# A change to a kernel

A Trainium2 kernel in Tile for eight cores. Each change is traced through the code before it is run; then its result is given, and at the end why.

## The inputs

From the reference program:

~~~python
kernel_name = 'mk_adj_resnorm_d2_adj_512_242202'
~~~

The reference program's inputs, by name, type and shape, before any split over the cores:

~~~text
x: bfloat16 [4096, 512]
adj: bfloat16 [4096, 4096]
L0_gnn_weight: bfloat16 [512, 512]
L0_gnn_linear_i: bfloat16 [1, 8, 64]
L0_gnn_linear_j: bfloat16 [1, 8, 64]
L1_gnn_Wks: bfloat16 [8, 512, 64]
L1_gnn_Wqs: bfloat16 [8, 512, 64]
L1_gnn_Wvs: bfloat16 [8, 512, 64]
L1_gnn_Wo: bfloat16 [8, 64, 512]
~~~

## The kernel

This version passes the check below. Parts that the changes do not touch are left out, as marked.

~~~python
import concourse.bass as bass
from concourse import mybir
from concourse.masks import make_identity
from contextlib import ExitStack
A = mybir.AluOpType
F = mybir.ActivationFunctionType
AX = mybir.AxisListType
ET = mybir.EngineType
bf = mybir.dt.bfloat16
f32 = mybir.dt.float32
SAFE_A = 20.0
SAFE_N = 600.0
TRIP_N = 590.0
BIG = float(2.0 ** 100)
CH0 = 4
BK = 2048
def input_shard_spec():
    s = ("core_a", "core_b", "hbm")
    return {"x": (s, None), "adj": (s, None)}
def kernel(tc, ins, outs):
    nc = tc.nc
    x, adj, out = ins["x"], ins["adj"], outs[0]
    W = ins["L0_gnn_weight"]
# ... lines 24 to 30 left out
    with ctx:
# ... lines 32 to 34 left out
        psm = ctx.enter_context(tc.psum_pool(name="psm", bufs=1))
        def ps0(shape, dt, name):
            return psm.tile(shape, dt, name=name, tag="p0", bufs=8, offset=0)
        def ps(shape, dt, name):
            return psm.tile(shape, dt, name=name, tag="ps", bufs=3, offset=5 * BK)
        def psd(shape, dt, name):
            return psm.tile(shape, dt, name=name, tag="pm", bufs=2, offset=6 * BK)
        def psd3(shape, dt, name):
            return psm.tile(shape, dt, name=name, tag="pm3", bufs=3, offset=5 * BK)
        nc.scalar.preload_act_table_set("natural_log_exp_and_others")
        xs = const.tile([128, 4, 512], bf, name="xs")
        nc.sync.dma_start(out=xs[:], in_=x.rearrange("(t p) f -> p t f", p=128))
        Ws = const.tile([128, 4, 512], bf, name="Ws", tag="Ws")
        nc.scalar.dma_start(out=Ws[:], in_=W.rearrange("(k p) f -> p k f", p=128))
        lrow = const.tile([8, 128], bf, name="lrow")
        nc.scalar.dma_start(out=lrow[0:4, :], in_=li.rearrange("a h o -> (a h o)").rearrange("(c p) -> c p", p=128))
        nc.scalar.dma_start(out=lrow[4:8, :], in_=lj.rearrange("a h o -> (a h o)").rearrange("(c p) -> c p", p=128))
        adg = const.tile([128, 4], bf, name="adg")
# ... lines 53 to 56 left out
        adr = [big.tile([128, 4, 8, 256], bf, name=f"adr{c}", tag="akt", bufs=2) for c in range(2)]
        def load_adj(c):
            for it in range(4):
                nc.sync.dma_start(out=adr[c][:, it], in_=adj[it * 128:(it + 1) * 128, :].rearrange("p (r q) -> p r q", r=8)[:, :, c * 256:(c + 1) * 256])
        load_adj(0)
        ident = const.tile([128, 128], bf, name="ident")
# ... lines 63 to 66 left out
        neye = const.tile([128, 128], bf, name="neye")
        nc.vector.tensor_scalar(out=neye[:], in0=ident[:], scalar1=-1.0, scalar2=1.0, op0=A.mult, op1=A.add)
        bigI = const.tile([128, 128], bf, name="bigI")
        nc.vector.tensor_scalar(out=bigI[:], in0=ident[:], scalar1=BIG, scalar2=None, op0=A.mult)
        sel8 = const.tile([8, 8, 128], bf, name="sel8", tag="sm")
        nc.vector.tensor_copy(sel8[:], ident[0:8, 0:8].unsqueeze(2).to_broadcast([8, 8, 128]))
        sel2f = const.tile([128, 2], bf, name="sel2f")
# ... lines 74 to 76 left out
        ones = const.tile([128, 1], bf, name="ones")
        nc.vector.memset(ones[:], 1.0)
        epst = const.tile([128, 1], f32, name="epst")
        nc.vector.memset(epst[:], 1e-5)
        bias01 = const.tile([128, 1], f32, name="bias01")
        nc.vector.memset(bias01[:], 0.01)
        one1 = const.tile([128, 1], f32, name="one1")
        nc.vector.memset(one1[:], 1.0)
        bd = const.tile([128, 4, 16], bf, name="bd")
        nc.vector.memset(bd[:], 0.0)
        MT = [const.tile([128, 8, 512], bf, name=f"MT{t}") for t in range(4)]
        x1 = const.tile([128, 4, 512], f32, name="x1")
        wk = const.tile([128, 4, 8, 64], bf, name="wk")
        wq = const.tile([128, 4, 8, 64], bf, name="wq")
        wv = const.tile([128, 4, 8, 64], bf, name="wv")
        VPo = [const.tile([128, 528], bf, name=f"VPo{t}", tag="o1", bufs=4) for t in range(4)]
        VPd = [const.tile([128, 8, 65], bf, name=f"VPd{t}", tag="o2", bufs=4) for t in range(4)]
        VF = [const.tile([128, 8, 2, 65], bf, name=f"VF{t}", tag="vf", bufs=4) for t in range(4)]
        cf = [const.tile([128, 8, 8], f32, name=f"cf{t}") for t in range(4)]
        ncf = [const.tile([128, 8, 2], f32, name=f"ncf{t}") for t in range(4)]
        rsum = const.tile([128, 4, 2], f32, name="rsum")
        emp = const.tile([128, 4], f32, name="emp")
        blk = const.tile([128, 128], bf, name="blk")
# ... lines 100 to 102 left out
        flg = const.tile([1, 1], mybir.dt.int32, name="flg")
        bads = const.tile([128, 5], f32, name="bads")
        flo = const.tile([128, 8], bf, name="flo")
        nc.gpsimd.memset(flo[:], 0.0)
        fla = const.tile([128, 8, 8], bf, name="fla")
        vpd = nc.dram_tensor("v0_all", [4, 128, 8, 528], bf)
        mone = const.tile([128, 1], f32, name="mone")
        nc.vector.memset(mone[:], -1.0)
        xsm32 = const.tile([128, 68], f32, name="xsm")
        xsm = xsm32[:].bitcast(bf)
        xsa = const.tile([128, 8, 68], f32, name="xsa")
        xT = wrk.tile([128, 4, 512], bf, name="xT", tag="U")
        wl = const.tile([128, 4, 16], bf, name="wl")
        GB = big.tile([128, 8, 512], bf, name="GB", tag="geo", bufs=1)
        VP = [big.tile([128, 8, 528], bf, name=f"VP{t}", tag="vv", bufs=4) for t in range(4)]
        def rstd_of(mv):
            t = wrk.tile([128, 1], f32, name="lnv")
            nc.scalar.activation(t[:], mv[:, 1:2], F.Ln, bias=epst[:])
            r = wrk.tile([128, 1], f32, name="rstd")
            nc.scalar.activation(r[:], t[:], F.Exp, scale=-0.5)
            return r
        with tc.manual_schedule(engines={ET.PE, ET.DVE, ET.Activation}):
# ... lines 125 to 129 left out
            WT = wrk.tile([128, 4, 512], bf, name="WT", tag="U")
# ... lines 131 to 153 left out
            ee4 = wrk.tile([128, 4, 8], bf, name="ee4")
            cc4 = wrk.tile([128, 4, 8], bf, name="cc4")
            gg4 = wrk.tile([128, 4, 8], bf, name="gg4")
            uub4 = wrk.tile([128, 4, 8], bf, name="uub4")
            gT = wrk.tile([8, 512], bf, name="gT", tag="b1", bufs=4)
            def own_a():
                ap = ps0([128, 64], f32, "aps")
                for t in range(4):
                    for kt in range(4):
                        nc.tensor.matmul(ap[:, t * 16:(t + 1) * 16], xT[:, kt, t * 128:(t + 1) * 128], wl[:, kt, :], start=(kt == 0), stop=(kt == 3))
                ac = wrk.tile([128, 4, 16], f32, name="ac")
                nc.vector.tensor_scalar(out=ac[:].rearrange("p t c -> p (t c)"), in0=ap[:], scalar1=SAFE_A, scalar2=-SAFE_A, op0=A.min, op1=A.max)
                nc.scalar.activation(ee4[:], ac[:, :, 8:16], F.Exp)
                nc.scalar.activation(gg4[:], ac[:, :, 0:8], F.Exp, scale=0.8)
                nc.scalar.activation(cc4[:], ac[:, :, 8:16], F.Exp, scale=-0.8)
                nc.scalar.copy(xsm32[:, 4:68], ap[:])
            def own_mm(t):
                wpt[t] = ps0([128, 512], f32, "wps")
                for kt in range(4):
                    nc.tensor.matmul(wpt[t][:], xT[:, kt, t * 128:(t + 1) * 128], Ws[:, kt, :], start=(kt == 0), stop=(kt == 3))
            def own_val(t):
                v = VPo[t][:, 0:520].rearrange("p (h o) -> p h o", h=8)
                nc.vector.tensor_tensor(out=v[:, :, 0:64], in0=wpt[t][:].rearrange("p (h o) -> p h o", h=8), in1=ee4[:, t, :].unsqueeze(2).to_broadcast([128, 8, 64]), op=A.mult)
                nc.scalar.copy(v[:, :, 64:65], ee4[:, t, :].unsqueeze(2))
                nc.scalar.copy(VPo[t][:, 520:528], cc4[:, t, :])
            def own_u():
                uu = wrk.tile([128, 4, 8], f32, name="uu")
                nc.vector.tensor_tensor(out=uu[:], in0=gg4[:], in1=cc4[:], op=A.max)
                nc.vector.tensor_tensor(out=uub4[:], in0=uu[:], in1=adg[:].unsqueeze(2).to_broadcast([128, 4, 8]), op=A.mult)
            def own_g():
                gps = ps0([8, 512], bf, "gps")
                for t in range(4):
                    nc.tensor.transpose(gps[:, t * 128:(t + 1) * 128], gg4[:, t, :], ident[:])
                nc.vector.tensor_copy(gT[:], gps[:])
            def own_diag(t):
                nc.gpsimd.tensor_tensor(out=VPd[t][:], in0=VPo[t][:, 0:520].rearrange("p (h o) -> p h o", h=8), in1=uub4[:, t, :].unsqueeze(2).to_broadcast([128, 8, 65]), op=A.mult)
            def bcast_g(h, cp):
                gb = ps0([128, 512], f32, "gb")
                nc.tensor.matmul(gb[:], sel8[:, h, :], gT[:], start=True, stop=True)
                cp(GB[:, h, :], gb[:])
            def diag_zero(eng, pid, c):
                for it in range(4):
                    if it // 2 == c:
                        d = adr[c][:, it, bass.ds(pid, 1), (it % 2) * 128:(it % 2) * 128 + 128].squeeze(1)
                        eng.tensor_tensor(out=d, in0=d, in1=neye[:], op=A.mult)
            for it in range(4):
                if it == 0:
                    diag_zero(nc.gpsimd, pidp, 0)
                nc.gpsimd.tensor_scalar(out=adr[0][:, it], in0=adr[0][:, it], scalar1=-1.0, scalar2=1.0, op0=A.add, op1=A.mult)
            va_, sa_ = nc.vector.tensor_copy, nc.scalar.copy
            own_a()
            own_g()
# ... lines 206 to 210 left out
            own_mm(2)
            bcast_g(2, va_)
            bcast_g(3, sa_)
            own_val(2)
            own_mm(3)
            bcast_g(6, va_)
            bcast_g(7, sa_)
            own_val(3)
            bcast_g(4, sa_)
            bcast_g(5, va_)
            own_u()
            xps = ps0([128, 4], f32, "xps")
# ... lines 223 to 237 left out
        accA = [psm.tile([128, 512], f32, name=f"accA{i}", offset=i * BK) for i in range(4)]
        accB = psm.tile([128, 512], f32, name="accB", offset=4 * BK)
# ... lines 240 to 243 left out
        def mask_tiles(t, r0):
            tp = ps([128, 2, 512], bf, "tpm")
            for rr in range(2):
                for i in range(4):
                    nc.tensor.transpose(tp[:, rr, i * 128:(i + 1) * 128], adr[t // 2][:, i, r0 + rr, (t % 2) * 128:(t % 2) * 128 + 128], ident[:])
            nc.scalar.activation(MT[t][:, r0:r0 + 2, :], tp[:], F.Identity, bias=one1[:])
        def coef(t):
            nc.vector.tensor_copy(cf[t][:], VP[t][:, :, 520:528])
            nc.vector.tensor_scalar(out=ncf[t][:], in0=cf[t][:, :, CH0:CH0 + 2], scalar1=-1.0, scalar2=None, op0=A.mult)
        def vfac(t, q):
            vv = VP[t][:, :, CH0 * 65:(CH0 + 2) * 65].rearrange("p r (h o) -> p r h o", h=2)
            nc.gpsimd.tensor_tensor(out=VF[t][:, :, q, :], in0=vv[:, :, q, :], in1=VP[t][:, :, 520 + CH0 + q:521 + CH0 + q].to_broadcast([128, 8, 65]), op=A.mult)
        slots = {}
        hold = {}
        Us = {}
        def weights_c(n):
            t, r = n // 8, n % 8
            Wc = wrk.tile([128, 2, 512], bf, name="Wc", tag="Wc", bufs=3)
            for q, h in enumerate(chs):
                sc = ps([128, 512], f32, "sc")
                nc.tensor.matmul(sc[:], ident[:], GB[:, h, :], start=True, stop=False, skip_group_check=True)
                for i in range(4):
                    nc.tensor.matmul(sc[:, i * 128:(i + 1) * 128], adr[t // 2][:, i, r, (t % 2) * 128:(t % 2) * 128 + 128], bigI[:], start=False, stop=(i == 3), skip_group_check=True)
                nc.scalar.activation(Wc[:, q, :], sc[:], F.Relu, bias=ncf[t][:, r, q:q + 1])
                slots[n, h] = Wc[:, q, :]
        def weights_u(n):
            t, r = n // 8, n % 8
            Up = wrk.tile([128, 2, 512], bf, name="Up", tag="Up")
            for q in range(2):
                nc.vector.tensor_scalar(out=Up[:, q, :], in0=GB[:, ahs[q], :], scalar1=cf[t][:, r, ahs[q]:ahs[q] + 1], scalar2=None, op0=A.max)
            Wp = wrk.tile([128, 2, 512], bf, name="Wp", tag="Wp", bufs=3)
            nc.gpsimd.tensor_tensor(out=Wp[:], in0=Up[:], in1=MT[t][:, r, :].unsqueeze(1).to_broadcast([128, 2, 512]), op=A.mult)
            U = Us[n] = wrk.tile([128, 4, 512], bf, name="U", tag="U")
            for q in range(2, na):
                nc.vector.tensor_scalar(out=U[:, q - 2, :], in0=GB[:, ahs[q], :], scalar1=cf[t][:, r, ahs[q]:ahs[q] + 1], scalar2=None, op0=A.max)
            for q in range(2):
                slots[n, ahs[q]] = Wp[:, q, :]
        def weights_d(n):
            t, r = n // 8, n % 8
            U = Us.pop(n)
            Wd = wrk.tile([128, 4, 512], bf, name="Wd", tag="Wd")
            nc.vector.tensor_tensor(out=Wd[:, 0:na - 2, :], in0=U[:, 0:na - 2, :], in1=MT[t][:, r, :].unsqueeze(1).to_broadcast([128, na - 2, 512]), op=A.mult)
            for q in range(2, na):
                slots[n, ahs[q]] = Wd[:, q - 2, :]
        def av0(n, hs):
            t, r = n // 8, n % 8
            for h in hs:
                for i in range(4):
                    dst = accA[i][:, h * 65:(h + 1) * 65] if h < 7 else accB[:, i * 65:(i + 1) * 65]
                    nc.tensor.matmul(dst, slots[n, h][:, i * 128:(i + 1) * 128], VP[t][:, r, h * 65:(h + 1) * 65], start=(n == 0 and h == 7 and i == 0), stop=False, skip_group_check=True)
        def av0f(n):
            t, r = n // 8, n % 8
            for i in range(4):
                nc.tensor.matmul(accA[i][:, CH0 * 65:(CH0 + nC) * 65], MT[t][:, r, i * 128:(i + 1) * 128], VF[t][:, r, 0:nC, :], start=(n == 0), stop=False, skip_group_check=True)
        def adj1_prep(it):
            v = adr[1][:, it].rearrange("p r q -> p (r q)")
            nc.scalar.activation(v, v, F.Identity, bias=mone[:], accum_out=rsum[:, it, 1:2])
        def adj0_sum(it):
            v = adr[0][:, it].rearrange("p r q -> p (r q)")
            nc.scalar.activation(v, v, F.Identity, accum_out=rsum[:, it, 0:1])
        def load_w1():
            for d, sname in ((wk, Wks), (wq, Wqs), (wv, Wvs)):
                nc.vector.tensor_copy(d[:, :, 0, 0:1].squeeze(2), VP[3][:, 0, 520:524])
                for k in range(4):
                    nc.sync.dma_start(out=d[:, k], in_=sname[:, k * 128:(k + 1) * 128, :].rearrange("h p o -> p h o"))
        def mean_wh():
            xsf = wrk.tile([128, 8], f32, name="xsf")
            nc.vector.tensor_reduce(out=xsf[:], in_=xsa[:].bitcast(bf)[:, :, 0:8].rearrange("p r c -> p c r"), axis=AX.X, op=A.add)
            xsv = wrk.tile([128, 4], f32, name="xsv")
            nc.vector.tensor_tensor(out=xsv[:], in0=xsf[:, 0:4], in1=xsf[:, 4:8], op=A.add)
            xh = wrk.tile([128, 2, 4], bf, name="xh")
            nc.vector.tensor_scalar(out=xh[:, 0, :], in0=xsv[:], scalar1=1.0 / 4096, scalar2=None, op0=A.mult)
            nc.vector.scalar_tensor_tensor(out=xh[:, 1, :], in0=xsv[:], scalar=1.0 / 4096, in1=xh[:, 0, :], op0=A.mult, op1=A.subtract)
            xw = hold["xw"] = wrk.tile([128, 8, 128], bf, name="xw", tag="y", bufs=5)
            nc.vector.tensor_copy(xw[:], xh[:].rearrange("p a b -> p (a b)").unsqueeze(2).to_broadcast([128, 8, 128]))
        def mean_mm(s):
            mps = ps([128, 512], f32, "mps")
            for k in range(4):
                nc.tensor.matmul(mps[:], hold["xw"][:, s * 4 + k, :], Ws[:, k, :], start=(k == 0), stop=(k == 3))
            if s == 0:
                hold["meanB"] = const.tile([128, 512], f32, name="meanB", tag="sm")
                nc.scalar.copy(hold["meanB"][:], mps[:])
            else:
                nc.vector.tensor_tensor(out=hold["meanB"][:], in0=hold["meanB"][:], in1=mps[:], op=A.add)
        def empties():
            nc.vector.tensor_tensor(out=emp[:], in0=rsum[:, :, 0], in1=rsum[:, :, 1], op=A.add)
            nc.vector.tensor_tensor(out=emp[:], in0=emp[:], in1=adg[:], op=A.add)
            nc.vector.tensor_scalar(out=emp[:], in0=emp[:], scalar1=-4096.0, scalar2=None, op0=A.is_equal)
        def add_mean(i):
            me = wrk.tile([128, 512], bf, name="me", tag="b1", bufs=4)
            nc.scalar.activation(me[:], hold['meanB'][:], F.Identity, scale=emp[:, i:i + 1])
            nc.gpsimd.tensor_tensor(out=xs[:, i, :], in0=me[:], in1=xs[:, i, :], op=A.add)
# ... lines 336 to 342 left out
        for n in range(32):
# ... lines 344 to 375 left out
            if n == 23:
                wo = const.tile([128, 4, 512], bf, name="wo", tag="Ws")
# ... lines 378 to 390 left out
        dm2 = psm.tile([128, 512], f32, name="dm2", offset=7 * BK)
        def warm(k):
            for _ in range(k):
                nc.tensor.matmul(dm2[:], ident[:], MT[3][:, 7, :], start=True, stop=True)
        KT = [big.tile([128, 2, 8, 512], bf, name=f"KT{t}", tag="akt", bufs=2) for t in range(2)]
        VV = [big.tile([128, 8, 528], bf, name=f"VV{t}", tag="vv", bufs=4) for t in range(4)]
        KTo = [const.tile([128, 4, 128], bf, name=f"KTo{t}", tag="o1", bufs=4) for t in range(4)]
        QV = [const.tile([128, 1032], bf, name=f"QV{t}", tag="vf", bufs=4) for t in range(4)]
        VVo = [QV[t][:, 0:520] for t in range(4)]
        QT = [QV[t][:, 520:1032].rearrange("p (a b) -> p a b", a=4) for t in range(4)]
        VVd = [const.tile([128, 520], bf, name=f"VVd{t}", tag="o2", bufs=4) for t in range(4)]
        den = wrk.tile([128, 4, 8], f32, name="den")
        rd = wrk.tile([128, 4, 8], f32, name="rd")
        def dens(i):
            nc.vector.tensor_scalar(out=den[:, i, 0:7], in0=accA[i][:, 0:455].rearrange("p (h o) -> p h o", h=7)[:, :, 64:65].squeeze(2), scalar1=1e-30, scalar2=None, op0=A.max)
# ... lines 406 to 411 left out
        KR = wrk.tile([128, 4, 512], bf, name="KR", tag="U")
        QR = wrk.tile([128, 4, 512], bf, name="QR", tag="U")
        warm(13)
        X1T = wrk.tile([128, 4, 4, 128], bf, name="X1T", tag="Wd")
        y1s = [wrk.tile([128, 8, 64], f32, name="y1", tag="y", bufs=5) for i in range(4)]
        mvs = [wrk.tile([128, 2], f32, name=f"mv{i}") for i in range(4)]
        rss = [None] * 4
        x1bs = [None] * 4
        def stage_7(i):
            nc.scalar.activation(y1s[i][:, 7, :], accB[:, i * 65:i * 65 + 64], F.Identity, scale=rd[:, i, 7:8])
        def stage_a(i):
            va = accA[i][:, 0:455].rearrange("p (h o) -> p h o", h=7)
            nc.vector.tensor_tensor(out=y1s[i][:, 0:7, :], in0=va[:, :, 0:64], in1=rd[:, i, 0:7].unsqueeze(2).to_broadcast([128, 7, 64]), op=A.mult)
        def stage_a1(i):
            for h in range(7):
                nc.scalar.activation(y1s[i][:, h, :], accA[i][:, h * 65:h * 65 + 64], F.Identity, scale=rd[:, i, h:h + 1])
        def stage_b(i):
            (nc.gpsimd if i else nc.vector).tensor_tensor(out=x1[:, i, :], in0=y1s[i][:].rearrange("p h o -> p (h o)"), in1=xs[:, i, :], op=A.add)
        def stage_ab():
            va = accA[0][:, 0:455].rearrange("p (h o) -> p h o", h=7)
            y = y1s[0][:].rearrange("p h o -> p (h o)")
            for h0, h1 in ((0, 4), (4, 7)):
                nc.vector.tensor_tensor(out=y1s[0][:, h0:h1, :], in0=va[:, h0:h1, 0:64], in1=rd[:, 0, h0:h1].unsqueeze(2).to_broadcast([128, h1 - h0, 64]), op=A.mult)
            nc.gpsimd.tensor_tensor(out=x1[:, 0, 0:256], in0=y[:, 0:256], in1=xs[:, 0, 0:256], op=A.add)
            nc.vector.tensor_tensor(out=x1[:, 0, 256:512], in0=y[:, 256:512], in1=xs[:, 0, 256:512], op=A.add)
            st = wrk.tile([128, 2, 6], f32, name="st2")
            for c in (1, 0):
                nc.vector.bn_stats(st[:, c, :], x1[:, 0, c * 256:(c + 1) * 256])
            nc.vector.bn_aggr(mvs[0][:], st[:])
        def stage_s(i):
            st = wrk.tile([128, 6], f32, name="st")
            nc.vector.bn_stats(st[:], x1[:, i, :])
            nc.vector.bn_aggr(mvs[i][:], st[:])
        def stage_r(i):
            t = wrk.tile([128, 1], f32, name="lnv")
            nc.scalar.activation(t[:], mvs[i][:, 1:2], F.Ln, bias=epst[:])
            rss[i] = wrk.tile([128, 1], f32, name=f"rs{i}")
            nc.scalar.activation(rss[i][:], t[:], F.Exp, scale=-0.5)
        def stage_x(i):
            x1bs[i] = wrk.tile([128, 512], bf, name="x1b", tag="b1", bufs=4)
            nc.vector.tensor_scalar(out=x1bs[i][:], in0=x1[:, i, :], scalar1=mvs[i][:, 0:1], scalar2=rss[i][:], op0=A.subtract, op1=A.mult)
        def stage_x1(i):
            nc.gpsimd.tensor_scalar(out=x1[:, i, :], in0=x1[:, i, :], scalar1=mvs[i][:, 0:1], scalar2=rss[i][:], op0=A.subtract, op1=A.mult)
        qfs = [None] * 4
        def diag_q(i):
            qfs[i] = wrk.tile([128, 4, 128], bf, name="qf", tag="y", bufs=5)
            nc.gpsimd.tensor_tensor(out=qfs[i][:], in0=QT[i], in1=KTo[i][:], op=A.mult)
        def diag_s(i, sd=None):
            if sd is None:
                sd = psm.tile([128, 8], f32, name="sd", offset=7 * BK)
            else:
                sd = accs[sd][1][:, 16 * (i % 2):16 * (i % 2) + 8]
            for hp in range(4):
                nc.tensor.matmul(sd[:, hp * 2:hp * 2 + 2], qfs[i][:, hp, :], sel2f[:], start=True, stop=True, skip_group_check=True)
            pdd = wrk.tile([128, 8], bf, name="pdd")
            nc.scalar.activation(pdd[:], sd[:, 0:8], F.Exp, scale=0.125, bias=bias01[:])
            nc.gpsimd.tensor_tensor(out=VVd[i][:].rearrange("p (h o) -> p h o", h=8), in0=VVo[i].rearrange("p (h o) -> p h o", h=8), in1=pdd[:].unsqueeze(2).to_broadcast([128, 8, 65]), op=A.mult)
# ... lines 469 to 472 left out
        def scores(b):
            g, t, r = b // 32, (b // 8) % 4, b % 8
            S = Ss[b] = psm.tile([128, 2, 4, 128], f32, name="S", bufs=2, offset=0)
            for hp in range(4):
                for e in range(2):
                    nc.tensor.matmul(S[:, e, hp, :], KT[t // 2][e * 64:(e + 1) * 64, t % 2, r, hp * 128:(hp + 1) * 128], QT[g][e * 64:(e + 1) * 64, hp, :], start=True, stop=True)
        def probs(b):
            g, t, r = b // 32, (b // 8) % 4, b % 8
            P = wrk.tile([128, 8, 128], bf, name="P", tag="Wc", bufs=3)
            Pm = Pms[b] = wrk.tile([128, 8, 128], bf, name="Pm", tag="Wp", bufs=3)
            S = Ss.pop(b)[:].rearrange("p e h i -> p (e h) i")
            n = 4 if b == 127 else 8
            for h in range(0, 8, n):
                nc.scalar.activation(P[:, h:h + n], S[:, h:h + n], F.Exp, scale=0.125)
                nc.vector.tensor_tensor(out=Pm[:, h:h + n], in0=P[:, h:h + n], in1=MT[t][:, r, g * 128:(g + 1) * 128].unsqueeze(1).to_broadcast([128, n, 128]), op=A.mult)
        def av1(b):
            g, t, r = b // 32, (b // 8) % 4, b % 8
            first = b % 32 == 0
            if first:
                accs[g] = (psm.tile([128, 512], f32, name=f"bA{g % 2}", offset=(4 + 2 * (g % 2)) * BK),
                           psm.tile([128, 512], f32, name=f"bB{g % 2}", offset=(5 + 2 * (g % 2)) * BK))
# ... lines 494 to 503 left out
            def part(shape, dt):
                n = 1
                for d in shape:
                    n *= d
                w = n if dt == f32 else (n + 1) // 2
                v = tile[:, pos[0]:pos[0] + w]
                pos[0] += w
                if dt != f32:
                    v = v.bitcast(dt)[:, 0:n]
                return v if len(shape) == 1 else v.rearrange("p (a b) -> p a b", a=shape[0]) if len(shape) == 2 else v.rearrange("p (a b c) -> p a b c", a=shape[0], b=shape[1])
            return part
        def new_sq():
            hold["SQ"] = wrk.tile([128, 4, 512], bf, name="SQ", tag="Wd")
        def part_ns(j, raw):
            sq = hold["sq", j] = hold["SQ"][:, j, :]
            nc.gpsimd.tensor_tensor(out=sq, in0=raw, in1=raw, op=A.mult)
        def part_nm(g, j):
            for hp in range(4):
                c = 64 + j * 8 + hp * 2
                nc.tensor.matmul(accs[g][1][:, c:c + 2], hold["sq", j][:, hp * 128:(hp + 1) * 128], sel2f[:], start=True, stop=True, skip_group_check=True)
        def bad_norm(g, j0, j1, c):
            nm = wrk.tile([128, 1], f32, name="nm")
            nc.vector.tensor_reduce(out=nm[:], in_=accs[g][1][:, 64 + j0 * 8:64 + j1 * 8], axis=AX.X, op=A.max)
            nc.vector.tensor_scalar(out=bads[:, c:c + 1], in0=nm[:], scalar1=TRIP_N, scalar2=None, op0=A.is_gt)
        def bad_a():
            am = wrk.tile([128, 1], f32, name="am")
            nc.vector.tensor_reduce(out=am[:], in_=xsa[:, :, 4:68], axis=AX.XY, op=A.max, apply_absolute_value=True)
            nc.vector.tensor_scalar(out=bads[:, 2:3], in0=am[:], scalar1=SAFE_A, scalar2=None, op0=A.is_gt)
        def check(g):
            bad = hold["bad"] = wrk.tile([128, 1], bf, name="bad")
            nc.vector.tensor_reduce(out=bad[:], in_=bads[:], axis=AX.X, op=A.max)
        def check_sum(g):
            nc.tensor.matmul(accs[g][1][0:1, 40:41], hold["bad"][:], ones[:], start=True, stop=True, skip_group_check=True)
            nc.vector.tensor_copy(flo[0:1, 0:1], accs[g][1][0:1, 40:41])
        def any_flag():
            fm = wrk.tile([1, 1], f32, name="fm")
            nc.vector.tensor_reduce(out=fm[:], in_=fla[0:1, :, 0:1].squeeze(2), axis=AX.X, op=A.max)
            nc.vector.tensor_copy(flg[:], fm[:])
        def exact():
            part = carver(big.tile([128, 4096], f32, name="ex0", tag="akt", bufs=2))
# ... lines 544 to 547 left out
            part = carver(big.tile([128, 4096], f32, name="ex2", tag="akt", bufs=2))
# ... lines 549 to 555 left out
            with tc.For_i(0, 8) as h:
# ... lines 557 to 559 left out
                fbC = psm.tile([128, 512], f32, name="fbC", offset=7 * BK)
                for ph in range(2):
                    if ph == 1:
                        nc.vector.tensor_scalar(out=mx, in0=mx, scalar1=-1.0, scalar2=None, op0=A.mult)
                    for r in range(8):
                        nc.sync.dma_start(out=ad, in_=adj[:, r * 512:(r + 1) * 512].rearrange("(i p) q -> p i q", p=128))
                        ab = psm.tile([128, 512], f32, name="fbA", offset=5 * BK)
# ... lines 567 to 574 left out
                        for i in range(4):
# ... lines 576 to 584 left out
                            fbT = psm.tile([128, 4, 128], bf, name="fbT", offset=6 * BK)
# ... lines 586 to 594 left out
            XT = wrk.tile([128, 4, 4, 128], bf, name="XT", tag="Wd")
            for i in range(4):
                y = wrk.tile([128, 512], f32, name="y", tag="y", bufs=5)
                nc.vector.tensor_tensor(out=y[:], in0=o0[:, i], in1=xr[:, i], op=A.add)
                st = wrk.tile([128, 6], f32, name="st")
                nc.vector.bn_stats(st[:], y[:])
                mv = wrk.tile([128, 2], f32, name="mv")
# ... lines 602 to 604 left out
                xb = wrk.tile([128, 512], bf, name="xb", tag="b1", bufs=4)
                nc.vector.tensor_copy(xb[:], x1[:, i, :])
                tp = psm.tile([128, 4, 128], bf, name="xtp", offset=0)
# ... lines 608 to 610 left out
                for w, dst in ((wk, KTo[i][:].rearrange("p a b -> p (a b)")), (wq, QV[i][:, 520:1032])):
                    kp = psm.tile([128, 4, 128], f32, name="xkp", offset=BK)
# ... lines 613 to 616 left out
                vp = psm.tile([128, 512], f32, name="xvp", offset=2 * BK)
# ... lines 618 to 620 left out
            K2 = [big.tile([128, 2, 8, 512], bf, name=f"K2{t}", tag="akt", bufs=2) for t in range(2)]
# ... lines 622 to 627 left out
            part = carver(big.tile([128, 2048], f32, name="ex1", tag="geo", bufs=1))
# ... lines 629 to 631 left out
            for e in range(2):
                lo, hi = e * 64, e * 64 + 64
                with tc.For_i(0, 4) as hp:
                    for g in range(4):
                        nc.vector.tensor_copy(qh[lo:hi, g], QV[g][lo:hi, bass.ds(hp * 128 + 520, 128)])
                    mx = wrk.tile([128, 4], f32, name="mx")
                    nc.vector.memset(mx[:], -3.0e38)
                    fb = psm.tile([128, 512], f32, name="fbX", offset=7 * BK)
                    tpv = fb[:, 256:512].bitcast(bf).rearrange("p (t i) -> p t i", t=4)
                    nc.vector.memset(num, 0.0)
                    for ph in range(2):
                        if ph == 1:
                            nc.vector.tensor_scalar(out=mx[:], in0=mx[:], scalar1=-1.0, scalar2=None, op0=A.mult)
                        for r in range(8):
                            ad = wrk.tile([128, 4, 512], bf, name="ad1", tag="Wd")
                            nc.sync.dma_start(out=ad[:], in_=adj[:, r * 512:(r + 1) * 512].rearrange("(i p) q -> p i q", p=128))
                            kc = wrk.tile([128, 4, 128], bf, name="kc", tag="b1", bufs=4)
# ... lines 649 to 653 left out
                            for g in range(4):
                                Sx = psm.tile([128, 512], f32, name="Sx", offset=6 * BK)
                                nc.tensor.matmul(Sx[:], qh[lo:hi, g, :], kc[lo:hi], start=True, stop=True)
                                ey = wrk.tile([128, 512], bf, name="ey", tag="Up")
                                nc.vector.memset(ey[:], 0.0)
                                nc.vector.tensor_scalar(out=ey[:, g * 128:(g + 1) * 128], in0=ident[:], scalar1=oh[:, r:r + 1], scalar2=None, op0=A.mult)
                                e1 = wrk.tile([128, 512], f32, name="e1", tag="y", bufs=5)
                                nc.vector.tensor_scalar(out=e1[:], in0=Sx[:], scalar1=0.125, scalar2=None, op0=A.mult)
                                nc.vector.scalar_tensor_tensor(out=e1[:], in0=ey[:], scalar=0.01, in1=e1[:], op0=A.mult, op1=A.add)
                                pn = wrk.tile([128, 512], f32, name="pn", tag="y", bufs=5)
# ... lines 664 to 666 left out
                                if ph == 0:
                                    cm = wrk.tile([128, 1], f32, name="cm")
# ... lines 669 to 671 left out
                                pe = wrk.tile([128, 512], bf, name="pe", tag="b1", bufs=4)
# ... lines 673 to 675 left out
                                pt = wrk.tile([128, 4, 128], bf, name="pt", tag="b1", bufs=4)
# ... lines 677 to 680 left out
                    for g in range(4):
                        dr = wrk.tile([128, 2], f32, name="dr")
                        nc.vector.reciprocal(dr[:, 0:1], num[:, g, 64:65])
                        av = wrk.tile([128, 65], bf, name="av")
                        nc.vector.tensor_scalar(out=av[:], in0=num[:, g, :], scalar1=dr[:, 0:1], scalar2=None, op0=A.mult)
                        nc.vector.tensor_copy(VVd[g][:, bass.ds(hp * 130 + e * 65, 65)], av[:])
            EX = [big.tile([128, 2, 8, 512], bf, name=f"EX{t}", tag="akt", bufs=2) for t in range(2)]
            with tc.collective(replica_groups=groups, shared_outs=[EX[t][:] for t in range(2)], sems=1) as cx:
                inc = 0
                for g in range(4):
                    tp = psm.tile([128, 4, 128], bf, name="xtp", offset=0)
                    at = wrk.tile([128, 8, 64], bf, name="xat", tag="b1", bufs=4)
# ... lines 693 to 695 left out
                    aT = wrk.tile([128, 4, 128], bf, name="aT", tag="b1", bufs=4)
                    nc.vector.tensor_copy(aT[:], tp[:])
                    yp = psm.tile([128, 512], f32, name="xyp", offset=BK)
                    for k in range(4):
                        nc.tensor.matmul(yp[:], aT[:, k, :], wo[:, k, :], start=(k == 0), stop=(k == 3))
                    y = wrk.tile([128, 512], f32, name="y", tag="y", bufs=5)
                    nc.vector.tensor_tensor(out=y[:], in0=yp[:], in1=x1[:, g, :], op=A.add)
                    st = wrk.tile([128, 6], f32, name="st")
                    nc.vector.bn_stats(st[:], y[:])
                    mv = wrk.tile([128, 2], f32, name="mv")
                    nc.vector.bn_aggr(mv[:], st[:])
                    rs = rstd_of(mv)
                    ob = wrk.tile([128, 512], bf, name="ob", tag="b1", bufs=4)
# ... lines 709 to 713 left out
        def fin_rd(g):
            bA, bB = accs[g]
            rd1 = hold["rd1"] = wrk.tile([128, 8], f32, name="rd1")
            nc.vector.reciprocal(rd1[:, 0:7], bA[:, 0:455].rearrange("p (h o) -> p h o", h=7)[:, :, 64:65].squeeze(2))
            nc.vector.reciprocal(rd1[:, 7:8], bB[:, 64:65])
            hold["at"] = wrk.tile([128, 8, 64], bf, name="at", tag="b1", bufs=4)
        def fin_norm(g, h0, h1):
            bA, bB = accs[g]
            va = bA[:, 0:455].rearrange("p (h o) -> p h o", h=7)
            at, rd1 = hold["at"], hold["rd1"]
            if h0 < 7:
                h2 = min(h1, 7)
                nc.vector.tensor_tensor(out=at[:, h0:h2, :], in0=va[:, h0:h2, 0:64], in1=rd1[:, h0:h2].unsqueeze(2).to_broadcast([128, h2 - h0, 64]), op=A.mult)
            if h1 == 8:
                nc.vector.tensor_scalar(out=at[:, 7, :], in0=bB[:, 0:64], scalar1=rd1[:, 7:8], scalar2=None, op0=A.mult)
        def fin_tr(g, k0, k1, a=None):
            tp = accs[g if a is None else a][1][:, 256:512].bitcast(bf).rearrange("p (k i) -> p k i", k=4)
            atf = hold["at"][:].rearrange("p h o -> p (h o)")
            for kt in range(k0, k1):
                nc.tensor.transpose(tp[:, kt, :], atf[:, kt * 128:(kt + 1) * 128], ident[:])
        def fin_tc(g, k0, k1, a=None, cp=nc.vector.tensor_copy):
            tp = accs[g if a is None else a][1][:, 256:512].bitcast(bf).rearrange("p (k i) -> p k i", k=4)
            if k0 == 0:
                hold["atT"] = wrk.tile([128, 4, 128], bf, name="atT", tag="b1", bufs=4)
            cp(hold["atT"][:, k0:k1], tp[:, k0:k1])
        def fin_wo(g, kt, c):
            cs = slice(c * 256, c * 256 + 256)
            nc.tensor.matmul(accs[g][0][:, cs], hold["atT"][:, kt, :], wo[:, kt, cs], start=(kt == 0 and c == 0), stop=(kt == 3), skip_group_check=True)
        def fin_res(g):
            y2 = hold["y2"] = wrk.tile([128, 512], f32, name="y2", tag="y", bufs=5)
            nc.vector.tensor_tensor(out=y2[:], in0=accs[g][0][:], in1=x1[:, g, :], op=A.add)
        def fin_ln(g):
            st = wrk.tile([128, 6], f32, name="st")
            nc.vector.bn_stats(st[:], hold["y2"][:])
            mv = hold["mv"] = wrk.tile([128, 2], f32, name="mv")
            nc.vector.bn_aggr(mv[:], st[:])
        def fin_lnv():
            t = hold["lnv"] = wrk.tile([128, 1], f32, name="lnv")
            nc.scalar.activation(t[:], hold["mv"][:, 1:2], F.Ln, bias=epst[:])
        def fin_rs():
            rs = hold["rs"] = wrk.tile([128, 1], f32, name="rstd")
            nc.scalar.activation(rs[:], hold["lnv"][:], F.Exp, scale=-0.5)
        def fin_out(g, cuts=1):
            mv, y2, rs = hold["mv"], hold["y2"], hold["rs"]
            w = 512 // cuts
            EOt = big.tile([128, cuts, 8, w], bf, name=f"EO{cuts}", tag="geo", bufs=1)
            EO = [EOt[:, c] for c in range(cuts)]
            with tc.collective(replica_groups=groups, shared_outs=[EOt[:]] + ([fla[:]] if g == 2 else []), sems=cuts + (g == 2)) as cc:
# ... lines 762 to 764 left out
                for c in range(cuts):
                    ob = wrk.tile([128, w], bf, name="ob", tag="b1", bufs=4)
# ... lines 767 to 776 left out
        def res_hi():
            hold["xh"] = wrk.tile([128, 2, 512], bf, name="xh", tag="Up")
            nc.gpsimd.tensor_copy(hold["xh"][:, 0], x1[:, 3, :])
        def res_lo():
            nc.gpsimd.tensor_tensor(out=hold["xh"][:, 1], in0=x1[:, 3, :], in1=hold["xh"][:, 0], op=A.subtract)
        def res_mm():
            for c in range(2):
                yps.append(psm.tile([128, 512], f32, name=f"yp{c}", offset=c * BK))
                for k in range(2):
                    nc.tensor.matmul(yps[c][:, 0:256], ident[:], hold["xh"][:, k, c * 256:c * 256 + 256], start=(k == 0), stop=False, skip_group_check=True)
        def at_step(b, f, *a):
            todo.setdefault(b, []).append((f, a))
        def step(b):
            if 0 < b < 127:
                scores(b + 1)
            if b in pre:
                pre[b]()
            probs(b)
            for f, a in todo.get(b, []):
                f(*a)
            if b > 1:
                av1(b - 2)
        for g in range(1, 4):
            b0 = 32 * g
            at_step(b0 + 2, fin_rd, g - 1)
            at_step(b0 + 2, fin_norm, g - 1, 0, 4)
            at_step(b0 + 4, fin_norm, g - 1, 4, 8)
            at_step(b0 + 6, fin_tr, g - 1, 0, 2)
            at_step(b0 + 8, fin_tr, g - 1, 2, 4)
            at_step(b0 + 9, fin_tc, g - 1, 0, 4)
            b1, b2 = (b0 + 18, b0 + 31) if g < 3 else (b0 + 11, b0 + 22)
            for k in range(8):
                at_step(b1 + k, fin_wo, g - 1, k // 2, k % 2)
            at_step(b1 + 8, fin_res, g - 1)
            at_step(b1 + 9, fin_ln, g - 1)
            at_step(b2, fin_lnv)
            at_step(b2 + 1, fin_rs)
            at_step(b2 + 2, fin_out, g - 1)
        with tc.collective(replica_groups=groups, shared_outs=[KT[t][:] for t in range(2)] + [VV[t][:] for t in range(4)], sems=8) as cc:
            incs = [None] * 8
            def bank(k):
                return lambda shape, dt, name: psm.tile(shape, dt, name=f"{name}_{k}", offset=k * BK)
            def stage_t(i, cp, pp):
                tp = hold["tp", i] = pp([128, 4, 128], bf, "tp1")
                for k in range(4):
                    nc.tensor.transpose(tp[:, k, :], x1bs[i][:, k * 128:(k + 1) * 128], ident[:])
                if cp is not None:
                    cp(X1T[:, i], tp[:])
            def stage_t2(i, pa, pb):
                for c, pp, cp in ((0, pa, nc.vector.tensor_copy), (1, pb, nc.scalar.copy)):
                    tp = pp([128, 4, 128], bf, f"tp{c}")
                    for k in (2 * c, 2 * c + 1):
                        nc.tensor.transpose(tp[:, k, :], x1bs[i][:, k * 128:(k + 1) * 128], ident[:])
                    cp(X1T[:, i, 2 * c:2 * c + 2], tp[:, 2 * c:2 * c + 2])
            def copy_t(i, cp):
                cp(X1T[:, i], hold["tp", i][:])
            def send_k(i):
                incs[2 * i] = cc.remote_dma_broadcast_einops(KT[i // 2][:, i % 2], KTo[i][:].rearrange("p a b -> p (a b)"), remote_sem=cc.sems[2 * i], repeat="R p f -> S p R f")
            def send_v(i):
                incs[2 * i + 1] = cc.remote_dma_broadcast_einops(VV[i][:, :, 0:520], VVo[i], remote_sem=cc.sems[2 * i + 1], repeat="R p f -> S p R f")
            def wait_k(i):
                cc.wait_inc(cc.sems[2 * i], incs[2 * i], acquire=[KT[i // 2][:, i % 2]])
            def wait_v(i):
                cc.wait_inc(cc.sems[2 * i + 1], incs[2 * i + 1], acquire=[VV[i][:, :, 0:520]])
            def norms(key, pp, h0=0, h1=4):
                cs = slice(h0 * 128, h1 * 128)
                hold["n", key] = pp([128, 512], f32, "n2")
                nc.tensor.matmul(hold["n", key][:, cs], blk[:], hold[key][:, cs], start=True, stop=True, skip_group_check=True)
            def guard(key, raw, dst, h0=0, h1=4):
                cs = slice(h0 * 128, h1 * 128)
                nc.vector.scalar_tensor_tensor(out=dst[:, cs], in0=hold["n", key][:, cs], scalar=SAFE_N, in1=raw[:, cs], op0=A.is_le, op1=A.mult)
            def square(pq, key, h0=0, h1=4):
                if h0 == 0:
                    hold[key] = wrk.tile([128, 512], bf, name="sq", tag="Up")
                nc.scalar.activation(hold[key][:, h0 * 128:h1 * 128], pq[:, h0:h1].rearrange("p a b -> p (a b)"), F.Square)
            def raw_copy(raw, pq, cp=nc.scalar.copy, h0=0, h1=4):
                cp(raw[:, h0 * 128:h1 * 128], pq[:, h0:h1].rearrange("p a b -> p (a b)"))
            def late(raw, pq, key, h0=0, h1=4):
                cs = slice(h0 * 128, h1 * 128)
                nc.vector.tensor_copy(raw[:, cs], pq[:, h0:h1].rearrange("p a b -> p (a b)"))
                if h0 == 0:
                    hold[key] = wrk.tile([128, 512], bf, name="sq", tag="Up")
                (nc.vector if h0 else nc.gpsimd).tensor_tensor(out=hold[key][:, cs], in0=raw[:, cs], in1=raw[:, cs], op=A.mult)
            def proj(w, i, dst, h0, h1, k0=0, k1=4):
                for hp in range(h0, h1):
                    for k in range(k0, k1):
                        nc.tensor.matmul(dst[:, hp, :], w[:, k, 2 * hp:2 * hp + 2, :], X1T[:, i, k, :], start=(k == 0), stop=(k == 3), skip_group_check=True)
            def piece(w, i, dst, p):
                proj(w, i, dst, p // 2, p // 2 + 1, p % 2 * 2, p % 2 * 2 + 2)
            def kflat(i):
                return KTo[i][:].rearrange("p a b -> p (a b)")
            def mm_k(i, pp, h0=0, h1=4):
                hold["kp", i] = pp([128, 4, 128], f32, "kp")
                proj(wk, i, hold["kp", i], h0, h1)
            def mm_q(i, pp, h0=0, h1=4):
                if h0 == 0:
                    hold["qp", i] = pp([128, 4, 128], f32, "qp")
                proj(wq, i, hold["qp", i], h0, h1)
            def guard_k(i):
                guard(("k", i), KR[:, i], kflat(i))
                send_k(i)
            def guard_q(i):
                guard(("q", i), QR[:, i], QV[i][:, 520:1032])
            def vdst(i):
                return VVo[i].rearrange("p (h o) -> p h o", h=8)[:, :, 0:64]
            def mm_v(i, k0, k1, pp):
                if k0 == 0:
                    hold["vp", i] = pp([128, 512], f32, "vp")
                for k in range(k0, k1):
                    nc.tensor.matmul(hold["vp", i][:], X1T[:, i, k, :], wv[:, k, :, :], start=(k == 0), stop=(k == 3))
            def copy_v(i, cp):
                cp(vdst(i), hold["vp", i][:].rearrange("p (h o) -> p h o", h=8))
                send_v(i)
            def part_k(i, p, pp):
                if p == 0:
                    hold["kp", i] = pp([128, 4, 128], f32, "kp")
                piece(wk, i, hold["kp", i], p)
                if p == 7:
                    late(KR[:, i], hold["kp", i], ("k", i))
            def part_kg(i, pp):
                norms(("k", i), pp)
                guard_k(i)
            def part_v(i, p, n, pp):
                if p == 0:
                    hold["vp", i] = pp([128, 512], f32, "vp")
                w = 512 * 4 // n
                k, c = p * 4 // n, p % (n // 4) * w
                nc.tensor.matmul(hold["vp", i][:, c:c + w], X1T[:, i, k, :], wv[:, k, c // 64:(c + w) // 64, :], start=(p == 0), stop=(k == 3), skip_group_check=True)
                if p == n - 1:
                    copy_v(i, nc.vector.tensor_copy)
            def part_q(i, p, g=None):
                if p == 0:
                    hold["qp", i] = bank(7)([128, 4, 128], f32, "qp")[:] if g is None else accs[g][1][:].rearrange("p (a b) -> p a b", a=4)
                if i == 1 and p == 6:
                    hold["qp", i] = bank(6)([128, 4, 128], f32, "qp")[:]
                piece(wq, i, hold["qp", i], p)
                if i == 1 and p == 5:
                    late(QR[:, i], hold["qp", i], ("q", i), 0, 3)
                if p == 7:
                    late(QR[:, i], hold["qp", i], ("q", i), 3 if i == 1 else 0)
            def part_q1(h0, h1, pp):
                norms(("q", 1), pp, h0, h1)
                guard(("q", 1), QR[:, 1], QV[1][:, 520:1032], h0, h1)
            def part_qg(i, g=None):
                norms(("q", i), bank(7) if g is None else (lambda *a: accs[g][1]))
                guard_q(i)
            def late_nm(g, j, i):
                hold["sq", j] = hold["q", i]
                part_nm(g, j)
            va_, sa_ = nc.vector.tensor_copy, nc.scalar.copy
            stage_7(0)
            stage_ab()
            stage_7(1)
            stage_a1(1)
            stage_b(1)
            dens(2)
            dens(3)
            nc.vector.reciprocal(rd[:, 2:4], den[:, 2:4])
            stage_r(0)
            stage_7(2)
            stage_7(3)
            stage_x(0)
            stage_a(2)
            stage_b(2)
            stage_t2(0, bank(5), bank(0))
            stage_s(1)
            warm(2)
            mm_k(0, bank(6), 0, 2)
            square(hold["kp", 0], ("k", 0), 0, 2)
            raw_copy(KR[:, 0], hold["kp", 0], va_, 0, 2)
            mm_k(0, bank(0), 2, 4)
            square(hold["kp", 0], ("k", 0), 2, 4)
            norms(("k", 0), bank(7), 0, 2)
            guard(("k", 0), KR[:, 0], kflat(0), 0, 2)
            raw_copy(KR[:, 0], hold["kp", 0], va_, 2, 4)
            mm_q(0, bank(2), 0, 2)
            norms(("k", 0), bank(4), 2, 4)
            guard(("k", 0), KR[:, 0], kflat(0), 2, 4)
            send_k(0)
            stage_r(1)
            stage_x(1)
            mm_q(0, bank(2), 2, 4)
            square(hold["qp", 0], ("q", 0))
            stage_s(2)
            raw_copy(QR[:, 0], hold["qp", 0])
            stage_a(3)
            stage_b(3)
            stage_t(1, sa_, bank(5))
            stage_r(2)
            mm_v(0, 0, 2, bank(1))
            norms(("q", 0), bank(7))
            mm_v(0, 2, 4, bank(1))
            copy_v(0, sa_)
            guard_q(0)
            stage_x(2)
            mm_k(1, bank(4))
            square(hold["kp", 1], ("k", 1))
            stage_t(2, va_, bank(5))
            raw_copy(KR[:, 1], hold["kp", 1], va_)
            wait_k(0)
            scores(0)
            norms(("k", 1), bank(7))
            guard_k(1)
            part_v(1, 0, 4, bank(6))
            scores(1)
            at_step(0, part_v, 1, 1, 4, bank(6))
            at_step(1, part_v, 1, 2, 4, bank(6))
            at_step(1, part_v, 1, 3, 4, bank(6))
            at_step(1, stage_s, 3)
            at_step(2, stage_r, 3)
            at_step(3, stage_x, 3)
            at_step(5, stage_t, 3, va_, bank(6))
            at_step(2, wait_v, 0)
            at_step(8, part_kg, 2, bank(7))
            for p in range(8):
                at_step(2 + p // 2, part_k, 2, p, bank(7))
                at_step(6 + p // 2, part_v, 2, p, 8, bank(6))
                at_step(10 + p // 2, part_k, 3, p, bank(7))
                at_step((14, 15, 15, 16, 17, 18, 19, 20)[p], part_v, 3, p, 8, bank(6))
                at_step(21 + p, part_q, 1, p)
                at_step(44 + p, part_q, 2, p, 0)
                at_step(76 + p, part_q, 3, p, 1)
            at_step(16, part_kg, 3, bank(7))
            at_step(6, wait_k, 1)
            at_step(9, wait_v, 1)
            at_step(14, wait_k, 2)
            at_step(17, wait_v, 2)
            at_step(22, wait_k, 3)
            at_step(25, wait_v, 3)
            pre[29] = lambda: part_q1(0, 3, bank(7))
            pre[30] = lambda: part_q1(3, 4, bank(6))
            at_step(55, part_qg, 2, 0)
            at_step(87, part_qg, 3, 1)
            at_step(58, late_nm, 0, 4, 2)
            at_step(91, late_nm, 1, 2, 3)
            for i in range(4):
                at_step((9, 45, 57, 88)[i], diag_q, i)
            at_step(31, diag_s, 0)
            at_step(59, diag_s, 1, 0)
            at_step(62, diag_s, 2, 0)
            at_step(94, diag_s, 3, 1)
            for i in range(4):
                at_step((34, 37, 66, 69)[i], stage_x1, i)
            at_step(15, new_sq)
            for j in range(4):
                at_step(16 + 2 * j, part_ns, j, KR[:, j])
                at_step(34 + j, part_nm, 0, j)
            for j in range(2):
                at_step(42 + 2 * j, part_ns, j, QR[:, j])
                at_step(67 + j, part_nm, 1, j)
            at_step(40, bad_norm, 0, 0, 4, 0)
            at_step(48, bad_a)
            at_step(63, bad_norm, 0, 4, 5, 3)
            at_step(71, bad_norm, 1, 0, 2, 1)
            at_step(93, bad_norm, 1, 2, 3, 4)
            at_step(94, check, 1)
            at_step(100, res_hi)
            at_step(103, res_lo)
            at_step(127, res_mm)
            at_step(96, check_sum, 1)
            at_step(126, any_flag)
            for b in range(25):
                step(b)
        for b in range(25, 128):
            step(b)
        dm3 = psm.tile([128, 512], f32, name="dm3", offset=2 * BK)
        def warm3(k):
            for _ in range(k):
                nc.tensor.matmul(dm3[:], ident[:], MT[3][:, 7, :], start=True, stop=True)
        av1(126)
        av1(127)
        fin_rd(3)
        warm3(2)
        at, rd1 = hold["at"], hold["rd1"]
        va = accs[3][0][:, 0:455].rearrange("p (h o) -> p h o", h=7)
        nc.scalar.activation(at[:, 7, :], accs[3][1][:, 0:64], F.Identity, scale=rd1[:, 7:8])
        fin_norm(3, 0, 4)
        fin_tr(3, 0, 2)
        fin_norm(3, 4, 7)
        fin_tc(3, 0, 2, cp=nc.scalar.copy)
        fin_tr(3, 2, 4, 2)
        warm3(1)
        fin_tc(3, 2, 4, 2)
        st2 = wrk.tile([128, 2, 6], f32, name="st2")
        mv = hold["mv"] = wrk.tile([128, 2], f32, name="mv")
        for c in range(2):
            cs = slice(c * 256, c * 256 + 256)
            for kt in range(4):
                nc.tensor.matmul(yps[c][:, 0:256], hold["atT"][:, kt, :], wo[:, kt, cs], start=False, stop=(kt == 3), skip_group_check=True)
            nc.vector.bn_stats(st2[:, c, :], yps[c][:, 0:256])
        nc.vector.bn_aggr(mv[:], st2[:])
        fin_lnv()
        fin_rs()
        hold["y2"] = [yps[c][:, 0:256] for c in range(2)]
        fin_out(3, 2)
        flag = nc.values_load(flg[0:1, 0:1], min_val=0, max_val=128)
        with tc.If(flag > 0):
            exact()
~~~

## The check

Each version is built for the chip and then run in the instruction-level simulator with its race detector on. The run must end, and the outputs must be finite and agree with the reference within bounds. A version can fail by a data race, a semaphore race, a deadlock, NaN or inf, wrong values, a read of memory that it has not written, or a refusal by the build. The simulator fills memory that was never written with NaN and refuses most reads of bytes that still belong to an earlier tile. Tile gives a tile its slot at its first write; tiles of one tag take their slots in the order in which the code first writes them, while other ready work may be reordered; a deadlock over slots is found when the kernel is built.

## Change 1, to the kernel above

~~~diff
--- before.py
+++ after.py
@@ -982,10 +982,10 @@
             at_step(0, part_v, 1, 1, 4, bank(6))
             at_step(1, part_v, 1, 2, 4, bank(6))
             at_step(1, part_v, 1, 3, 4, bank(6))
-            at_step(1, stage_s, 3)
-            at_step(2, stage_r, 3)
-            at_step(3, stage_x, 3)
-            at_step(5, stage_t, 3, va_, bank(6))
+            at_step(3, stage_s, 3)
+            at_step(5, stage_r, 3)
+            at_step(6, stage_x, 3)
+            at_step(9, stage_t, 3, va_, bank(6))
             at_step(2, wait_v, 0)
             at_step(8, part_kg, 2, bank(7))
             for p in range(8):
@@ -1014,20 +1014,20 @@
             at_step(31, diag_s, 0)
             at_step(59, diag_s, 1, 0)
             at_step(62, diag_s, 2, 0)
-            at_step(94, diag_s, 3, 1)
+            at_step(92, diag_s, 3, 1)
             for i in range(4):
                 at_step((34, 37, 66, 69)[i], stage_x1, i)
             at_step(15, new_sq)
             for j in range(4):
                 at_step(16 + 2 * j, part_ns, j, KR[:, j])
-                at_step(34 + j, part_nm, 0, j)
+                at_step((38, 39, 39, 40)[j], part_nm, 0, j)
             for j in range(2):
                 at_step(42 + 2 * j, part_ns, j, QR[:, j])
-                at_step(67 + j, part_nm, 1, j)
-            at_step(40, bad_norm, 0, 0, 4, 0)
+                at_step(71 + j, part_nm, 1, j)
+            at_step(42, bad_norm, 0, 0, 4, 0)
             at_step(48, bad_a)
             at_step(63, bad_norm, 0, 4, 5, 3)
-            at_step(71, bad_norm, 1, 0, 2, 1)
+            at_step(74, bad_norm, 1, 0, 2, 1)
             at_step(93, bad_norm, 1, 2, 3, 4)
             at_step(94, check, 1)
             at_step(100, res_hi)
~~~

### Trace

1. Hunks.
- Hunk 1: `stage_s`, `stage_r`, `stage_x`, `stage_t` for i=3 move from steps 1, 2, 3, 5 to 3, 5, 6, 9. They touch `mvs[3]`, `rss[3]`, tag `b1`, PSUM bank 6 (`tp1_6`) and `X1T[:, 3]`.
- Hunk 2a: `diag_s(3, 1)` moves from 94 to 92. It touches `accs[1][1]` columns 16 to 23, `pdd` and `VVd[3]`.
- Hunk 2b: `part_nm(0, j)` moves from 34..37 to 38, 39, 39, 40. It touches `accs[0][1]` columns 64 to 95 and the `SQ` slices.
- Hunk 2c: `part_nm(1, j)` moves from 67, 68 to 71, 72. It touches `accs[1][1]` columns 64 to 79.
- Hunk 2d: `bad_norm(0,...)` moves from 40 to 42 and `bad_norm(1, 0, 2, 1)` from 71 to 74. They write `bads` columns 0 and 1.

2. Is the chain for i=3 still in order? `mvs[3]` is filled at step 3 by `nc.vector.bn_aggr(mvs[i][:], st[:])`. Step 5 reads it for `rss[3]`, step 6 reads both and writes `x1bs[3]`, and step 9 transposes that. The first reader of `X1T[:, 3]` is `part_k(3, 0)`, listed by `at_step(10 + p // 2, part_k, 3, p, bank(7))`, so at step 10. `KR`, `VPd` and the like are not involved. `stage_x1(3)` overwrites `x1[:, 3]` only at step 69. Names and data are there in time.

3. Do the `b1` slots keep their order? The first writes remain `x1b` 0, 1, 2, 3, then `at` at step 34. Nothing else of tag `b1` is printed between steps 3 and 6, so the order is unchanged.

4. Who owns bank 6 around step 9? `bank(k)` returns a new `psm.tile` at `offset=k * BK`. Part_v(1) takes bank 6 before the loop, ends with p=3 at step 1, and `copy_v` drains it. Formerly `stage_t(3)` used bank 6 at step 5, between the two projections. `at_step(6 + p // 2, part_v, 2, p, 8, bank(6))` gives steps 6, 6, 7, 7, 8, 8, 9, 9 for p=0..7. The tile `hold["vp", 2]` is created only at `if p == 0`, in step 6, and serves all eight pieces.

5. What is the order inside step 9? `at_step` appends, and `step` runs `for f, a in todo.get(b, [])`. The `at_step(9, stage_t, 3, va_, bank(6))` line precedes the `for p in range(8)` loop. The list is therefore `stage_t(3)`, `part_v(2, 6)`, `part_v(2, 7)`, then `wait_v(1)` and `diag_q(0)`. With n=8, w=256: p=0..5 have added k=0, 1, 2 for both halves. p=6 and p=7 are k=3, with `stop=(k == 3)`, and come after the transposes.

6. What do the two tiles need of one another? `stage_t` makes `tp1_6` at 6*BK and its first `nc.tensor.transpose` needs that bank. The bank belongs to `vp_6`, whose last accessors are the k=3 matmuls and `copy_v(i, nc.vector.tensor_copy)` under `if p == n - 1`. Releasing `vp_6` depends on all of them, and the matmuls stand later in TensorE's program. If TensorE keeps the written order, the transpose waits for the release, the release waits for `part_v(2, 6)`, and that matmul is queued behind the transpose. This is a cycle over a slot, found when the kernel is built.

7. Can the order be broken up? `part_v(2, 6)` reads `X1T[:, 2, 3]` and `wv`, both ready, and does not need `tp1_6`. A scheduler free to move ready work could run p=6, p=7 and the copy first, then the transposes. The tiles have different names, so tag order does not forbid it. The only printed `tc.manual_schedule` block, with PE, DVE and Activation, closes before `accA`. Whether the main part is under a second one lies in lines that are left out. So the cycle is certain in written order, and escapable if the scheduler reorders TensorE here.

8. Could the mix instead give wrong sums silently? The Trainium skill's page on PSUM says that a transpose of 2-byte elements clears the bank's bits and overwrites. Had both tiles been live together, k=3 would overwrite the sums of k=0..2. The slot release forbids that overlap, so a value error is not met first.

9. Hunk 2a. `diag_q(3)` writes `qfs[3]` at step 88, before 92. `part_qg(3, 1)` writes the whole bank of `accs[1][1]` at 87, `late_nm` writes columns 80 to 87 at 91, and `diag_s` writes 16 to 23 at 92. `bad_norm(1, 2, 3, 4)` reads 80 to 87 at 93. Columns are disjoint and every matmul here is a single `start=True` write. Group 3's accumulators arrive with `av1(96)` at step 98, so bank 7 is still group 1's.

10. Hunk 2b. `fin_rd(0)` reads `bB[:, 64:65]` at 34, so column 64 may be overwritten at 38. `fin_norm(0, 4, 8)` at 36 reads columns 0 to 63. `fin_tr(0)` at 38 and 40 writes columns 256 onward and clears bits, but no group is open there. `part_q(2, 0, 0)` overwrites the bank from step 44, and `bad_norm` reads at 42. `part_ns(0, QR)` refills slice 0 at 42, after `part_nm(0, 0)` at 38; slice 1 is refilled at 44 after 39. These close.

11. Hunk 2c and 2d. `fin_rd(1)` reads column 64 at 66 and `fin_norm(1, 4, 8)` runs at 68, ahead of 71. `part_nm(1, 1)` is at 72, `bad_norm` at 74, `part_q(3, 0, 1)` at 76. `check` reads `bads` at 94, after columns 0 to 4 are written (42, 74, 48, 63, 93).

12. Weighing. Hunk 2 holds in every place. In hunk 1, `stage_t(3)` claims bank 6 in the middle of `part_v(2)`'s accumulation, and the last pieces and the draining copy are written after it. The expected first failure is a slot deadlock at build. The doubt is a scheduler that lifts the two ready matmuls over the blocked transpose, in which case the version would pass.

Verdict before the run: it deadlocks (chance of passing: 33 in 100).

### Result

The version deadlocked.

~~~text
concourse.bass_interp.DeadlockException: Deadlock detected!
Tile tp1_6_3183 (needed by I-3184, InstMatmult from kernel.py::822) is waiting for a slot of tag 'offset=12288 bytes=2048 bufs=1 align_bytes=32' of pool 'psm' (bufs=1); all of that tag's slots are held by vp_6_3108.
If the tiles on a line above must be live at the same time, raise bufs= for their tag or give some of them another tag.
If tiles on the same bytes must be live at the same time, give one of them other bytes, for example with offset= or a larger ring window.
Core 0, ins I-3185, InstMatmult from kernel.py::822 deadlocked waiting for instruction I-3184, InstMatmult from kernel.py::822 to start in instruction I-3185
Core 0, ins I-3186, InstMatmult from kernel.py::822 deadlocked waiting for instruction I-3184, InstMatmult from kernel.py::822 to start in instruction I-3186
Core 0, ins I-3188, InstTensorCopy from kernel.py::824 deadlocked waiting for instruction I-3184, InstMatmult from kernel.py::822 to complete in instruction I-3188
Core 0, ins I-3188, InstTensorCopy from kernel.py::824 deadlocked waiting for instruction I-3186, InstMatmult from kernel.py::822 to complete in instruction I-3188
Core 0, ins I-3188, InstTensorCopy from kernel.py::824 deadlocked waiting for instruction I-3187, InstMatmult 
~~~

## Trying a fix

Step 6 found this fault: `tp1_6_3183` is the tile of `stage_t(3)`, needed by its first transpose, I-3184. `vp_6_3108` is `part_v(2)`'s tile, and offset 12288 is 6 * `BK`. The message is cut after I-3187. The repair needs a bank with no open accumulation at step 9.

~~~diff
--- before.py
+++ after.py
@@ -986,5 +986,5 @@
             at_step(5, stage_r, 3)
             at_step(6, stage_x, 3)
-            at_step(9, stage_t, 3, va_, bank(6))
+            at_step(9, stage_t, 3, va_, bank(7))
             at_step(2, wait_v, 0)
             at_step(8, part_kg, 2, bank(7))
~~~

Bank 7's last user is `part_kg(2)` at step 8, whose `guard_k` reads `n2_7` before step 9. Its next user is `part_k(3, 0)` at step 10, which needs `X1T[:, 3]` anyway. The transposes therefore wait only on earlier work, and `vp_6` drains undisturbed. No PSUM is added. The remaining risk is a second fault in the moved norm steps, which the trace found closed, or in left-out lines. Chance of passing: 90 in 100.

The patched version passed the check.

The run confirms that bank 7 is free at step 9 and that no second fault lay behind the first; the patched version was not run on a chip. The patch cures the fault for the check and gives up none of the moved steps. It was not the one remedy: "needs a bank with no open accumulation at step 9" overstates, since by the printed order bank 6 is drained once `part_v(2, 7)` and its copy are done. Hunk 2 was not tested alone.

## Why change 1 failed

Tile's release rule decides the case: a tile at a fixed offset keeps its bytes until all its accessors are done. Where the tag at that offset has one slot (`bufs=1`), a new tile there whose first write stands in TensorE's order ahead of a remaining TensorE access to the old one can never start.

Before the change the transposes stood at step 5, in a gap between two accumulations: `part_v(1)` was copied out at step 1, and `part_v(2)` opened its tile at step 6.

On a chip. The build stops while the instructions are being ordered, so no program exists and nothing reaches a chip.

The trace in hindsight. Steps 5 and 6 decided the cause and hold: pieces 0 to 5 carry k=0, 1, 2, and pieces 6 and 7 carry k=3. Step 7 has one false reason: "The tiles have different names, so tag order does not forbid it." The message gives one tag for that offset whatever the names; pieces 6 and 7 escape tag order because they are not first writes of `vp_6`. Its hope that the scheduler might lift the ready matmuls was a guess, resting on left-out lines about a second `tc.manual_schedule`; the result settles that they were not lifted. The closures in steps 9 to 11 recount correctly, and the patched version keeps all of hunk 2.

To carry over. When a step that opens a tile at a fixed PSUM offset with one slot (`bufs=1`) is rescheduled, list the first and last user of every tile on the same bytes, and within a shared step follow registration order: where TensorE keeps the written order, the new tile must not fall between the pieces of an accumulation still open there.
